# A change to a kernel

A Trainium2 kernel in Tile for eight cores. Each change is traced through the code before it is run; then its result is given, and at the end why.

## The inputs

From the reference program:

~~~python
kernel_name = 'mk_prb_d1_jaxref_r4_fc8c6e'
_drawn_inputs = setup_float32
def setup_float32(seed: int=0):
    np.random.seed(seed)
    _w = jnp.asarray
    def _L0_attn_setup():
        import jax, jax.numpy as jnp
        import numpy as np
        H = 16
        D_IN = 512
        D_H = D_IN // H
        key = jax.random.key(0)
        k1, k2, k3 = jax.random.split(key, 3)
        b, L = (2, 512)
        x = jax.random.normal(k1, (b, L, D_IN), dtype=jnp.float32)
        W_qkv = jax.random.normal(k2, (3 * D_IN, D_IN), dtype=jnp.float32) * D_IN ** (-0.5)
        W_o = jax.random.normal(k3, (D_IN, D_IN), dtype=jnp.float32) * D_IN ** (-0.5)
        return {'x': x, 'W_qkv': W_qkv, 'W_o': W_o}
    _L0_attn_in = _L0_attn_setup()
    def _L0_ffn_setup():
        import jax, jax.numpy as jnp
        import numpy as np
        EPS = 1e-06
        Q_B = 128.0
        def layer_norm(x):
            mean = jnp.mean(x, axis=-1, keepdims=True)
            var = jnp.var(x, axis=-1, keepdims=True)
            return (x - mean) / jnp.sqrt(var + EPS)
        def absmax_quant(x):
            gamma = jnp.max(jnp.abs(x), axis=-1, keepdims=True)
            x_hat = jnp.clip(x * Q_B / gamma, -Q_B + EPS, Q_B - EPS)
            return x_hat * gamma / Q_B
        def ternarize_weights(w):
            gamma = jnp.mean(jnp.abs(w))
            return jnp.sign(jnp.round(w / (gamma + EPS))) * gamma
        def bitlinear(x, w):
            xn = layer_norm(x)
            x_hat = xn + jax.lax.stop_gradient(absmax_quant(xn) - xn)
            w_hat = w + jax.lax.stop_gradient(ternarize_weights(w) - w)
            return jnp.einsum('bsd,od->bso', x_hat, w_hat)
        key = jax.random.key(0)
        k1, k2, k3 = jax.random.split(key, 3)
        B, S, D = (4, 512, 512)
        x = jax.random.normal(k1, (B, S, D), dtype=jnp.float32)
        w_fc = jax.random.normal(k2, (4 * D, D), dtype=jnp.float32) / np.sqrt(D)
        w_proj = jax.random.normal(k3, (D, 4 * D), dtype=jnp.float32) / np.sqrt(4 * D)
        return {'x': x, 'w_fc': w_fc, 'w_proj': w_proj}
    _L0_ffn_in = _L0_ffn_setup()
    _d = {'L0_attn_x': _L0_attn_in['x'], 'L0_attn_W_qkv': _L0_attn_in['W_qkv'], 'L0_attn_W_o': _L0_attn_in['W_o'], 'L0_ffn_w_fc': _L0_ffn_in['w_fc'], 'L0_ffn_w_proj': _L0_ffn_in['w_proj']}
    _x0 = _d['L0_attn_x']
    _d['L0_attn_x'] = jax.random.normal(jax.random.fold_in(jax.random.key(0), 1), (8, 1024, 512), dtype=_x0.dtype)
    del _x0
    return _d
def setup_float32(seed=0):
    import zlib
    import numpy as np
    out = dict(_drawn_inputs(seed))
    spreads = {}
    factors = {}
    for name, (base, spread) in spreads.items():
        noise = np.random.default_rng([zlib.crc32(name.encode()), seed]).standard_normal(out[name].shape)
        drawn = base * np.exp(spread * noise) if base else spread * noise
        out[name] = jnp.asarray(drawn.astype(out[name].dtype))
    for name, factor in factors.items():
        out[name] = (out[name] * factor).astype(out[name].dtype)
    return out
def setup_inputs():
    return {k: jnp.asarray(v).astype(jnp.bfloat16) for k, v in setup_float32(0).items()}
~~~

## The kernel

This version passes the check below.

~~~python
from contextlib import ExitStack
from concourse import bass, mybir
from concourse.libnrt import get_dma_mask_from_physical
from concourse.masks import make_identity
from concourse.replica_groups import CoreAddress, logical_to_physical_core_id
F32, BF16 = mybir.dt.float32, mybir.dt.bfloat16
AF, ALU, AX = mybir.ActivationFunctionType, mybir.AluOpType, mybir.AxisListType
ET = mybir.EngineType
ALL8 = [list(range(8))]
CORES = ("core_a", "core_b", "hbm")
def input_shard_spec():
    return {
        "L0_attn_x": (CORES, None, None),
        "L0_ffn_w_fc": (CORES, None),
        "L0_ffn_w_proj": (None, CORES),
    }
def route(arm, src, dst):
    base = arm.logical - arm.logical % 8
    s = logical_to_physical_core_id(base + src, arm.node_id_4)
    d = logical_to_physical_core_id(base + dst, arm.node_id_4)
    a = CoreAddress.from_physical(d)
    return a.pnc, a.rid, get_dma_mask_from_physical(s, d)
def kernel(tc, ins, outs):
    nc = tc.nc
    x, wqkv, wo = ins["L0_attn_x"], ins["L0_attn_W_qkv"], ins["L0_attn_W_o"]
    wfc, wproj, out = ins["L0_ffn_w_fc"], ins["L0_ffn_w_proj"], outs[0]
    S32 = 32 ** -0.5
    with (
        ExitStack() as stack,
        tc.sbuf_pool(name="per", bufs=1) as per,
        tc.sbuf_pool(name="ov", bufs=1) as ov,
        tc.sbuf_pool(name="wk", bufs=2) as wk,
        tc.psum_pool(name="ps", bufs=3) as ps,
        tc.psum_pool(name="pm", bufs=1) as pm,
        tc.tile_pool(name="dr", bufs=1, space=bass.MemoryType.DRAM) as dr,
        tc.manual_schedule(engines={ET.PE, ET.Activation, ET.DVE, ET.Pool, ET.SP}),
    ):
        x_sb = per.tile([128, 2, 4, 512], BF16, name="x_sb")
        xnT = per.tile([128, 4, 1024], BF16, name="xnT")
        s2b = per.tile([128, 1024], F32, name="s2b")
        woT = per.tile([128, 4, 512], BF16, name="woT")
        wfcA = per.tile([128, 8, 1024], BF16, name="wfcA")
        wpA = per.tile([128, 8, 1024], BF16, name="wpA")
        KT = per.tile([128, 12 * 342], BF16, name="KT")
        V33 = per.tile([128, 32, 4, 33], BF16, name="V33")
        O = per.tile([128, 8, 512], BF16, name="O")
        ident = per.tile([128, 128], BF16, name="ident")
        ones_b = per.tile([128, 128], BF16, name="ones_b")
        ones_f = per.tile([128, 128], F32, name="ones_f")
        mv = per.tile([128, 8, 2], F32, name="mv")
        r1 = per.tile([128, 8], F32, name="r1")
        nmr1 = per.tile([128, 8], F32, name="nmr1")
        s2 = per.tile([128, 8], F32, name="s2")
        s2p = per.tile([128, 2, 8], BF16, name="s2p")
        tmp8 = per.tile([128, 8], F32, name="tmp8")
        part = per.tile([128, 2], F32, name="part")
        partA = per.tile([128, 8, 2], F32, name="partA")
        psm = per.tile([128, 2], F32, name="psm")
        ngam = per.tile([128, 2], F32, name="ngam")
        thr = per.tile([128, 2], F32, name="thr")
        nthr = per.tile([128, 2], F32, name="nthr")
        eps5 = per.tile([128, 1], F32, name="eps5")
        m2 = per.tile([128, 4, 2], F32, name="m2")
        bq = per.tile([128, 4], F32, name="bq")
        negC = per.tile([128, 4], F32, name="negC")
        blk = per.tile([128, 4], BF16, name="blk")
        eps6 = per.tile([128, 1], F32, name="eps6")
        Rb = per.tile([128, 512], F32, name="Rb")
        off = [0]
        def early(shape, name, at=None):
            n = 2
            for s in shape[1:]:
                n *= s
            if at is not None:
                return ov.tile(shape, BF16, name=name, offset=at)
            t = ov.tile(shape, BF16, name=name, offset=off[0])
            off[0] += (n + 31) // 32 * 32
            return t
        wraw = early([128, 12, 512], "wraw")
        wT = early([128, 4, 1536], "wT")
        QN = early([128, 12 * 342], "QN")
        woraw = early([128, 4, 512], "woraw")
        wfraw = early([128, 2, 512], "wfraw")
        wpraw = early([128, 4, 256], "wpraw")
        wfT = early([128, 4, 256], "wfT")
        wpT = early([128, 2, 512], "wpT")
        wfq = early([128, 1024], "wfq", 8192)
        wpq = early([128, 1024], "wpq", 10240)
        Vc = early([128, 32, 128], "Vc", 0)
        sqs = early([128, 2, 1024], "sq")
        dg = early([128, 2, 8, 128], "dg")
        vsb2 = [early([114, 1536], f"vsb{i}") for i in range(2)]
        xr = x[0].rearrange("(jh p a) d -> jh p a d", jh=2, a=4)
        wr = wqkv.rearrange("(et p) d -> p et d", p=128)
        nc.sync.dma_start(out=x_sb[:, 0, 0:2], in_=xr[0, :, 0:2])
        nc.scalar.dma_start(out=x_sb[:, 0, 2:4], in_=xr[0, :, 2:4])
        nc.sync.dma_start(out=wraw[:, 0:4], in_=wr[:, 0:4])
        nc.scalar.dma_start(out=wraw[:, 4:8], in_=wr[:, 4:8])
        nc.sync.dma_start(out=wraw[:, 8:12], in_=wr[:, 8:12])
        nc.sync.dma_start(out=x_sb[:, 1], in_=xr[1])
        nc.sync.dma_start(out=wfraw[:], in_=wfc.rearrange("(k p) d -> p k d", p=128))
        nc.sync.dma_start(out=wpraw[:], in_=wproj.rearrange("(k p) f -> p k f", p=128))
        nc.sync.dma_start(out=woraw[:], in_=wo.rearrange("(k p) d -> p k d", p=128))
        nc.scalar.preload_act_table_set("natural_log_exp_and_others")
        make_identity(nc, ident[:])
        nc.vector.memset(ones_b[:], 1.0)
        nc.vector.memset(ones_f[:], 1.0)
        nc.vector.memset(eps5[:], 1e-5)
        nc.vector.memset(blk[:], 0.0)
        for b in range(4):
            nc.vector.memset(blk[32 * b : 32 * b + 32, b : b + 1], 1.0)
        nc.vector.memset(eps6[:], 1e-6)
        nc.vector.memset(V33[:, :, :, 32:33], 1.0)
        early_ps = [True]
        mi_n, hold = [0], [False]
        def mi(shape, dt, name):
            if early_ps[0]:
                return ps.tile(shape, dt, name=name, tag="s")
            mi_n[0] += 1
            tag = "mb" if hold[0] or mi_n[0] % 2 else "ma"
            return pm.tile(shape, dt, name=name, tag=tag, bufs=1)
        def mm(o, l, r, st, sp):
            nc.tensor.matmul(o, lhsT=l, rhs=r, start=st, stop=sp)
        def copy(eng, o, i):
            if eng is nc.scalar:
                nc.scalar.activation(o, i, AF.Copy)
            else:
                eng.tensor_copy(o, i)
        xn_tiles = {}
        def ln_half(jh, eng):
            c = slice(4 * jh, 4 * jh + 4)
            for a in range(4):
                st = wk.tile([128, 6], F32, name="bst")
                nc.vector.bn_stats(st[:], x_sb[:, jh, a])
                nc.vector.bn_aggr(mv[:, 4 * jh + a], st[:])
            v = mv[:, c, 1]
            nc.scalar.activation(tmp8[:, c], v, AF.Ln, bias=eps5[:])
            nc.scalar.activation(r1[:, c], tmp8[:, c], AF.Exp, scale=-0.5)
            nc.vector.scalar_tensor_tensor(nmr1[:, c], mv[:, c, 0], -1.0, r1[:, c], ALU.mult, ALU.mult)
            for a in range(4):
                t = 4 * jh + a
                xn = wk.tile([128, 512], BF16, name="xn", bufs=4)
                eng.tensor_scalar(xn[:], x_sb[:, jh, a], r1[:, t : t + 1], nmr1[:, t : t + 1], ALU.mult, ALU.add)
                xn_tiles[jh, a] = xn
        def ln2():
            nc.vector.tensor_tensor(s2[:], r1[:], r1[:], ALU.mult)
            nc.vector.tensor_tensor(s2[:], s2[:], mv[:, :, 1], ALU.mult)
            nc.scalar.activation(s2[:], s2[:], AF.Ln, bias=eps6[:])
            nc.scalar.activation(s2[:], s2[:], AF.Exp, scale=-0.5)
            nc.vector.tensor_copy(s2p[:, 0], s2[:])
            nc.vector.tensor_tensor(s2p[:, 1], s2[:], s2p[:, 0], ALU.subtract)
            for i in range(2):
                for jh in range(2):
                    c = slice(4 * jh, 4 * jh + 4)
                    nc.vector.tensor_tensor(dg[:, i, c], ident[:].unsqueeze(1).to_broadcast([128, 4, 128]),
                                            s2p[:, i, c].unsqueeze(2).to_broadcast([128, 4, 128]), ALU.mult)
        def s2bc(jh):
            p = mi([128, 4, 128], F32, "pmb")
            for i in range(2):
                mm(p[:], ones_b[:], dg[:, i, 4 * jh : 4 * jh + 4], i == 0, i == 1)
            nc.vector.tensor_copy(s2b[:].rearrange("q (jh p a) -> q jh a p", jh=2, a=4)[:, jh], p[:])
        def xT(jh, a0, dst, engs, pool=None):
            p = mi([128, 2, 4, 128], BF16, "pmt")
            for i in range(2):
                for dc in range(4):
                    nc.tensor.transpose(p[:, i, dc], xn_tiles[jh, a0 + i][:, dc * 128 : dc * 128 + 128], ident[:])
            d = dst[:].rearrange("q dc (jh p a) -> q jh a dc p", jh=2, a=4)
            for i in range(2):
                copy(engs[i], d[:, jh, a0 + i], p[:, i])
        def wtrans(et0, eng):
            p = mi([128, 2, 4, 128], BF16, "pmw")
            for i in range(2):
                for dc in range(4):
                    nc.tensor.transpose(p[:, i, dc], wraw[:, et0 + i, dc * 128 : dc * 128 + 128], ident[:])
            copy(eng, wT[:].rearrange("q dc (et e) -> q et dc e", e=128)[:, et0 : et0 + 2], p[:])
        bounds = [0, 86, 171, 257, 342]
        qk_eng = [0]
        def qkproj(ch, et0, engs):
            t0, t1 = bounds[ch], bounds[ch + 1]
            n = t1 - t0
            p = mi([128, 2, 2, 86], F32, "pmq")
            for qk in range(2):
                for e in range(2):
                    for dc in range(4):
                        b = 341 * qk
                        mm(p[:, qk, e, :n], wT[:, dc, (et0 + e) * 128 : (et0 + e) * 128 + 128],
                           xnT[:, dc, b + t0 : b + t1], dc == 0, dc == 3)
            for qk, dst in ((0, QN), (1, KT)):
                d = dst[:].rearrange("q (t e) -> q e t", e=12)[:, et0 : et0 + 2, t0:t1]
                copy(engs[qk], d, p[:, qk, :, :n])
        def norms(ch):
            sq = sqs
            nm = wk.tile([128, 2], F32, name="nm", bufs=1)
            dq = wk.tile([128, 2, 128], BF16, name="dq", bufs=1)
            def n1():
                q, k = QN[:, 1024 * ch : 1024 * ch + 1024], KT[:, 4 + 1024 * ch : 1028 + 1024 * ch]
                nc.vector.tensor_tensor(sq[:, 0], q, q, ALU.mult)
                nc.vector.tensor_tensor(sq[:, 1], k, k, ALU.mult)
            def n2():
                p = mi([128, 2, 8, 4], F32, "pmn")
                for i in range(2):
                    for t in range(8):
                        mm(p[:, i, t], sq[:, i, 128 * t : 128 * t + 128], blk[:], True, True)
                nc.vector.tensor_reduce(nm[:], p[:].rearrange("p i t b -> p i (t b)"), AX.X, ALU.max)
                for i in range(2):
                    nc.vector.tensor_scalar(dq[:, i], ident[:], nm[:, i : i + 1], None, ALU.mult)
            def n3():
                p = mi([128, 2, 128], F32, "pmd")
                mm(p[:], ones_b[:], dq[:], True, True)
                nc.vector.tensor_reduce(m2[:, ch], p[:], AX.X, ALU.max)
                e = bq[:, ch : ch + 1]
                nc.vector.tensor_scalar(e, m2[:, ch, 0:1], m2[:, ch, 1:2], 1e-30, ALU.mult, ALU.add)
                nc.scalar.activation(e, e, AF.Ln)
                nc.scalar.activation(e, e, AF.Exp, scale=0.5)
                nc.vector.tensor_scalar(e, e, -1.02 * S32, 70.0, ALU.mult, ALU.add)
                nc.vector.tensor_scalar(negC[:, ch : ch + 1], e, 0.0, None, ALU.min)
                ready.add(ch)
            return n1, n2, n3
        ready = set()
        qd = {}
        QR = {}
        def qstore(ch):
            t = dr.tile([128, 1024], BF16, name=f"qd{ch}")
            nc.sync.dma_start(out=t[:], in_=QN[:, 1024 * ch : 1024 * ch + 1024])
            qd[ch] = t
        def qload(ch, qc):
            t = per.tile([128, 2, 1024], BF16, name="QR", bufs=4)
            src = qd[ch][:].rearrange("(a d) j -> d a j", a=4)
            for rg in range(4):
                nc.sync.dma_start(out=t[32 * rg : 32 * rg + 32], in_=src[:, 2 * qc : 2 * qc + 2])
            QR[ch, qc] = t
        vd = dr.tile([342, 1536], BF16, name="vd")
        vsbs = {}
        def vproj(vt, ec):
            if ec == 0:
                vsbs[vt] = vsb2[vt % 2]
            p = mi([114, 512], F32, "pmv")
            tk = 682 + 114 * vt
            for dc in range(4):
                mm(p[:], xnT[:, dc, tk : tk + 114], wT[:, dc, ec * 512 : ec * 512 + 512], dc == 0, dc == 3)
            nc.vector.tensor_copy(vsbs[vt][:, ec * 512 : ec * 512 + 512], p[:])
            if ec == 2:
                nc.sync.dma_start(out=vd[114 * vt : 114 * vt + 114], in_=vsbs[vt][:])
                h0, h1 = ((0, 10), (10, 20), (20, 32))[vt]
                vf = vd[:].flatten()[1024 : 1024 + 16384 * 32].rearrange("(hh p e) -> p hh e", p=128, e=128)
                nc.sync.dma_start(out=Vc[:, h0:h1], in_=vf[:, h0:h1])
                nc.gpsimd.tensor_copy(V33[:, h0:h1, :, 0:32], Vc[:, h0:h1].rearrange("q h (b d) -> q h b d", b=4))
        Pt = {}
        def step(segs):
            P = per.tile([128, 4, 512], BF16, name="P", bufs=6)
            w = 512 // len(segs)
            h0 = segs[0][1]
            for pair in range(2):
                s = ps.tile([128, 2, 512], F32, name="s", tag="s")
                for n, (c, h, half) in enumerate(segs):
                    q = QR[h // 4, min(c, 1)]
                    jq = 256 * (h % 4) + (128 if c == 3 else 0)
                    j = 4 + 256 * h + 128 * half
                    for i in range(2):
                        b = 2 * pair + i
                        sl = slice(32 * b, 32 * b + 32)
                        rhs = q[sl, :, jq : jq + 256] if c == 0 else q[sl, (0, 0, 1, 1)[c], jq : jq + w]
                        mm(s[:, i, n * w : n * w + w], KT[sl, j : j + 128], rhs, True, True)
                nc.scalar.activation(P[:, 2 * pair : 2 * pair + 2], s[:], AF.Exp, scale=S32, bias=negC[:, h0 // 4 : h0 // 4 + 1])
            for n, (c, h, half) in enumerate(segs):
                Pt[c, h, half] = (P, n * w, w)
        tiles_of = {0: (0, 1, 2, 3), 1: (4, 5), 2: (6,), 3: (7,)}
        def pv(c, hs):
            ts = tiles_of[c]
            p = mi([128, 4, 33], F32, "pmo")
            n = 0
            for h in hs:
                for i in range(len(ts)):
                    for half in range(2):
                        P, o, w = Pt[c, h, half]
                        for b in range(4):
                            mm(p[:, n], P[:, b, o + 128 * i : o + 128 * i + 128], V33[:, 2 * h + half, b],
                               half == 0 and b == 0, half == 1 and b == 3)
                    n += 1
            rl = wk.tile([128, 4, 1], F32, name="rl")
            nc.vector.reciprocal(rl[:, :n], p[:, :n, 32:33])
            if len(hs) == 1:
                o, q, l = O[:, ts[0] : ts[0] + n, 32 * hs[0] : 32 * hs[0] + 32], p[:, :n, 0:32], rl[:, :n]
            else:
                o = O[:, ts[0], 32 * hs[0] : 32 * hs[0] + 32 * n].rearrange("q (h d) -> q h d", h=n)
                q, l = p[:, :n, 0:32], rl[:, :n]
            nc.vector.tensor_tensor(o, q, l.to_broadcast([128, n, 32]), ALU.mult)
        hT = None
        def ffn1(ft, t2):
            r, k = ft // 2, ft % 2
            p = mi([128, 512], F32, "pmf")
            for dc in range(4):
                mm(p[:], wfcA[:, r, dc * 256 + 128 * k : dc * 256 + 128 * k + 128], xnT[:, dc, 512 * t2 : 512 * t2 + 512], dc == 0, dc == 3)
            nc.vector.tensor_tensor(hT[:, ft, 512 * t2 : 512 * t2 + 512], p[:], s2b[:, 512 * t2 : 512 * t2 + 512], ALU.mult)
        AA, VV = (nc.scalar, nc.scalar), (nc.vector, nc.vector)
        ln_half(0, nc.vector)
        for i in range(4):
            wtrans(2 * i, nc.scalar)
        xT(0, 0, xnT, VV)
        xT(0, 2, xnT, VV)
        for i in range(4, 6):
            wtrans(2 * i, nc.scalar)
        for i in range(3):
            qkproj(0, 2 * i, AA)
        ln_half(1, nc.vector)
        for i in range(3, 6):
            qkproj(0, 2 * i, AA)
        qstore(0)
        qload(0, 0)
        n1, n2, n3 = norms(0)
        n1()
        for i in range(3):
            qkproj(1, 2 * i, AA)
        xT(1, 0, xnT, AA)
        n2()
        for i in range(3, 6):
            qkproj(1, 2 * i, AA)
        xT(1, 2, xnT, AA)
        n3()
        qstore(1)
        qload(1, 0)
        for ec in range(3):
            vproj(0, ec)
        nc.vector.tensor_reduce(part[:, 0:1], wfraw[:], AX.XY, ALU.add, apply_absolute_value=True)
        nc.vector.tensor_reduce(part[:, 1:2], wpraw[:], AX.XY, ALU.add, apply_absolute_value=True)
        def g_exchange():
            with tc.collective(replica_groups=ALL8, shared_outs=[partA[:]], sems=1) as cc:
                (rv,) = cc.sems
                inc = cc.remote_dma_broadcast_einops(partA[:], part[:], remote_sem=rv, repeat="R p f -> S p R f")
                cc.wait_inc(rv, inc, acquire=[partA[:]])
        g_exchange()
        def fc_trans():
            p = mi([128, 4, 2, 128], BF16, "pmx")
            for k in range(2):
                for dc in range(4):
                    nc.tensor.transpose(p[:, dc, k], wfraw[:, k, dc * 128 : dc * 128 + 128], ident[:])
            nc.vector.tensor_copy(wfT[:].rearrange("q dc (k f) -> q dc k f", k=2), p[:])
            p = mi([128, 2, 4, 128], BF16, "pmy")
            for k in range(2):
                for oc in range(4):
                    nc.tensor.transpose(p[:, k, oc], wpraw[:, oc, k * 128 : k * 128 + 128], ident[:])
            nc.vector.tensor_copy(wpT[:].rearrange("q k (oc o) -> q k oc o", oc=4), p[:])
        def gamma():
            nc.vector.tensor_reduce(psm[:], partA[:].rearrange("p r f -> p f r"), AX.X, ALU.add)
            p = mi([128, 2], F32, "pmg")
            mm(p[:], ones_f[:], psm[:], True, True)
            nc.vector.tensor_scalar(ngam[:], p[:], -(2.0 ** -20), None, ALU.mult)
            nc.vector.tensor_scalar(thr[:], ngam[:], -0.5, 0.5e-6, ALU.mult, ALU.add)
            nc.vector.tensor_scalar(nthr[:], thr[:], -1.0, None, ALU.mult)
        def ternary(i):
            raw, q, dst = ((wfT, wfq, wfcA), (wpT, wpq, wpA))[i]
            flat = raw[:].rearrange("q a b -> q (a b)")
            pos = wk.tile([128, 1024], BF16, name="pos", bufs=1)
            nc.vector.tensor_scalar(pos[:], flat, thr[:, i : i + 1], None, ALU.is_gt)
            nc.vector.scalar_tensor_tensor(q[:], flat, nthr[:, i : i + 1], pos[:], ALU.is_lt, ALU.subtract)
            with tc.collective(replica_groups=ALL8, shared_outs=[dst[:]], sems=1) as cc:
                (rv,) = cc.sems
                inc = cc.remote_dma_broadcast_einops(dst[:], q[:], remote_sem=rv, repeat="R p f -> S p R f")
                cc.wait_inc(rv, inc, acquire=[dst[:]])
        def wo_trans():
            for k0 in range(0, 4, 2):
                p = mi([128, 2, 4, 128], BF16, "pmz")
                for i in range(2):
                    for dc in range(4):
                        nc.tensor.transpose(p[:, i, dc], woraw[:, k0 + i, dc * 128 : dc * 128 + 128], ident[:])
                nc.vector.tensor_copy(woT[:].rearrange("q dc (k e) -> q k dc e", k=4)[:, k0 : k0 + 2], p[:])
        early_ps[0] = False
        fills = []
        F = lambda c, f: fills.append((c, f))
        def norm_items(ch):
            n1, n2, n3 = norms(ch)
            return [(0, n1), (400, n2), (100, n3)]
        def mix(*cols):
            n = max(map(len, cols))
            for i in range(n):
                for c in cols:
                    if i < len(c):
                        F(*c[i])
        QI = lambda ch: [(750, lambda i=i: qkproj(ch, 2 * i, VV)) for i in range(6)]
        VI = lambda vt: [(1050, lambda ec=ec: vproj(vt, ec)) for ec in range(3)]
        SL = lambda ch: [(0, lambda: (qstore(ch), qload(ch, 0)))]
        mix([(900, fc_trans)] + QI(2)[:4], norm_items(1) + [(100, gamma), (0, lambda: ternary(0))])
        mix(QI(2)[4:] + SL(2) + VI(1), [(0, lambda: ternary(1)), (0, ln2)])
        mix(QI(3), norm_items(2) + [(600, lambda: s2bc(0)), (600, lambda: s2bc(1))])
        mix(SL(3) + VI(2), norm_items(3))
        F(900, wo_trans)
        def start_late():
            nonlocal hT
            hT = ov.tile([128, 16, 1024], BF16, name="hT", offset=0)
        F(0, start_late)
        F(0, lambda: late_tiles())
        F(0, lambda: rsum1())
        for t2 in range(2):
            for ft in range(16):
                F(1050, lambda ft=ft, t2=t2: ffn1(ft, t2))
        done = [0.0]
        def run_fill(target):
            while fills and done[0] < target:
                c, f = fills.pop(0)
                done[0] += c
                f()
        stepsA = [[(0, h, half)] for h in range(16) for half in range(2)]
        stepsB = [[(1, h, 0), (1, h, 1)] for h in range(16)]
        for c in (2, 3):
            stepsB += [[(c, h + i, half) for i in range(2) for half in range(2)] for h in range(0, 16, 2)]
        pend = []
        def after(segs):
            hs = [h for c, h, half in segs if half == 1]
            if hs:
                pend.append((segs[0][0], hs))
        gel = [False]
        def gelu():
            gel[0] = True
            for jh in range(2):
                for g in range(4):
                    v = hT[:, 4 * g : 4 * g + 4, 512 * jh : 512 * jh + 512]
                    nc.scalar.activation(v, v, AF.Gelu, scale=ngam[:, 0:1])
            nc.scalar.preload_act_table_set("natural_log_exp_and_others")
        st_sb = per.tile([128, 8, 2], F32, name="st_sb")
        sc = per.tile([128, 8], F32, name="sc")
        nmu = per.tile([128, 8], F32, name="nmu")
        def late_tiles():
            nonlocal t2b, h2s, hs2, ob
            t2b = ov.tile([128, 8, 512], BF16, name="t2b", offset=32768)
            hs2 = ov.tile([128, 8, 512], BF16, name="hs2", offset=40960)
            ob = [ov.tile([128, 512], BF16, name=f"ob{i}", offset=49152 + 1024 * i) for i in range(2)]
            h2s = ov.tile([128, 16, 512], BF16, name="h2", offset=51200)
        t2b = h2s = hs2 = ob = None
        def h_tok(ft, jh, a):
            return hT[:, ft, 512 * jh + a : 512 * jh + 512 : 4]
        def fold(jh, k):
            v = hT[:, :, 512 * jh : 512 * jh + 512]
            A = nc.vector.tensor_tensor
            if k < 8:
                A(h2s[:, 2 * k : 2 * k + 2], v[:, 2 * k : 2 * k + 2], v[:, 2 * k : 2 * k + 2], ALU.mult)
            elif k < 12:
                g = 2 * (k - 8)
                A(h2s[:, g : g + 2], h2s[:, g : g + 2], h2s[:, 8 + g : 10 + g], ALU.add)
                A(hs2[:, g : g + 2], v[:, g : g + 2], v[:, 8 + g : 10 + g], ALU.add)
            else:
                A(h2s[:, 0:4], h2s[:, 0:4], h2s[:, 4:8], ALU.add)
                A(hs2[:, 0:4], hs2[:, 0:4], hs2[:, 4:8], ALU.add)
        def stats(jh):
            p = mi([128, 4, 2], F32, "pms")
            for a in range(4):
                for i, src in enumerate((hs2, h2s)):
                    for g in range(4):
                        mm(p[:, a, i : i + 1], src[:, g, a:512:4], ones_b[:, 0:1], g == 0, g == 3)
            nc.vector.tensor_scalar(st_sb[:, 4 * jh : 4 * jh + 4], p[:], 1.0 / 2048, None, ALU.mult)
        def stats_fin2(jh):
            c = slice(4 * jh, 4 * jh + 4)
            mu, ms = st_sb[:, c, 0], st_sb[:, c, 1]
            t = tmp8[:, c]
            nc.vector.tensor_scalar(nmu[:, c], mu, -1.0, None, ALU.mult)
            nc.vector.tensor_tensor(t, mu, mu, ALU.mult)
            nc.vector.tensor_tensor(t, ms, t, ALU.subtract)
            nc.vector.tensor_scalar(t, t, 0.0, None, ALU.max)
            nc.scalar.activation(t, t, AF.Ln, bias=eps6[:])
            nc.scalar.activation(sc[:, c], t, AF.Exp, scale=-0.5)
            nc.vector.tensor_scalar(sc[:, c], sc[:, c], ngam[:, 1:2], None, ALU.mult)
        def rsum1():
            v = wpA[:].rearrange("q r (k o) -> q (r k) o", k=2)
            w = hs2[:]
            nc.gpsimd.tensor_tensor(w, v[:, 0:8], v[:, 8:16], ALU.add)
            for n in (4, 2, 1):
                nc.gpsimd.tensor_tensor(w[:, 0:n], w[:, 0:n], w[:, n : 2 * n], ALU.add)
        def rsum2():
            p = mi([128, 512], F32, "pmr")
            mm(p[:], ones_b[:], hs2[:, 0], True, True)
            nc.vector.tensor_copy(Rb[:], p[:])
        yp = {}
        ysb = {}
        def ffn2(t, part_, tag="ma"):
            a, jh = t // 2, t % 2
            if part_ == 0:
                yp[t] = pm.tile([128, 512], F32, name="yp", tag=tag, bufs=1)
                hold[0] = True
            p = yp[t]
            for ft in range(4 * part_, 4 * part_ + 4):
                mm(p[:], h_tok(ft, jh, a), wpA[:, ft // 2, (ft % 2) * 512 : (ft % 2) * 512 + 512], ft == 0, ft == 15)
            if part_ == 3:
                hold[0] = False
                c = 4 * jh + a
                u = wk.tile([128, 512], F32, name="u", bufs=4)
                nc.vector.tensor_copy(u[:], p[:])
                yp[t] = u
        def comb(t):
            a, jh = t // 2, t % 2
            c, u = 4 * jh + a, yp[t]
            nc.vector.scalar_tensor_tensor(u[:], Rb[:], nmu[:, c : c + 1], u[:], ALU.mult, ALU.add)
            merge(t, lambda o, base: nc.vector.scalar_tensor_tensor(o, u[:], sc[:, c : c + 1], base, ALU.mult, ALU.add), ("f",))
        parts = {t: set() for t in range(8)}
        def merge(t, add, got):
            a, jh = t // 2, t % 2
            base = t2b[:, t] if parts[t] else x_sb[:, jh, a]
            parts[t].update(got)
            if len(parts[t]) < 5:
                add(t2b[:, t], base)
                return
            o = ob[t % 2]
            add(o[:], base)
            send(t, o)
        oTs = {}
        def otrans(t, d0, d1):
            p = mi([128, 4, 128], BF16, "pmot")
            for dc in range(d0, d1):
                nc.tensor.transpose(p[:, dc], O[:, t, dc * 128 : dc * 128 + 128], ident[:])
            oT = wk.tile([128, 4, 128], BF16, name="oT", bufs=3)
            nc.vector.tensor_copy(oT[:, d0:d1], p[:, d0:d1])
            oTs[t] = oT
        def oproj(t, d0, d1):
            a, jh = t // 2, t % 2
            oT = oTs[t]
            q = mi([128, 512], F32, "pmop")
            for dc in range(d0, d1):
                mm(q[:], oT[:, dc], woT[:, dc], dc == d0, dc == d1 - 1)
            merge(t, lambda o, base: nc.vector.tensor_tensor(o, q[:], base, ALU.add), range(d0, d1))
        def send(t, ob_):
            a, jh = t // 2, t % 2
            rv = col.sems[t]
            for arm in tc.SwitchCoreId([ET.Pool, ET.SP], n=128):
                me = arm.logical % 8
                pnc, rid, mask = route(arm, me, 0)
                col.remote_dma(gd[t, me], ob_[:], remote_sem=rv, pid=pnc, routing_id=rid, dma_engine_mask=mask)
                if me == 0:
                    n = sum(bin(route(arm, q, 0)[2]).count("1") for q in range(8))
                    col.wait_inc(rv, n, acquire=[gd[t]])
                    nc.sync.dma_start(out=o_t[a, jh], in_=gd[t])
        gd = nc.dram_tensor("gath", [8, 8, 128, 512], BF16)
        o_t = out.rearrange("r (jh p a) d -> a jh r p d", jh=2, a=4)
        col = None
        def open_gather():
            nonlocal col
            col = stack.enter_context(tc.collective(replica_groups=ALL8, shared_outs=[gd[:]], sems=8))
        def OP(t, d0=0, d1=4):
            F(100 * (d1 - d0), lambda: otrans(t, d0, d1))
            F(262 * (d1 - d0), lambda: oproj(t, d0, d1))
        late_c = []
        F(300, rsum2)
        F(0, gelu)
        F(0, open_gather)
        def first_pair():
            for pt in range(4):
                for a in range(2):
                    ffn2(2 * a, pt, ("ma", "mb")[a])
        F(8400, first_pair)
        for t in range(4):
            OP(t)
        order = [(0, 1), (1, 1), (2, 0), (2, 1), (3, 0), (3, 1)]
        ops = []
        for a, jh in order:
            ops += [(1050, lambda t=2 * a + jh, pt=pt: ffn2(t, pt)) for pt in range(4)]
        side = []
        for jh in range(2):
            side += [(0, lambda jh=jh, k=k: fold(jh, k)) for k in range(13)]
            side += [(300, lambda jh=jh: stats(jh)), (0, lambda jh=jh: stats_fin2(jh))]
            side += [(0, lambda t=2 * a + jh: comb(t)) for a in range(2)]
        for k, it in enumerate(ops):
            F(*it)
            for _ in range(2 if k >= 2 else 1):
                if side:
                    F(*side.pop(0))
            if k % 4 == 3 and k >= 11:
                a, jh = order[k // 4]
                late_c.append(2 * a + jh)
            if not side:
                while late_c:
                    t = late_c.pop(0)
                    F(0, lambda t=t: comb(t))
        GEL = 13000
        tot = sum(c for c, _ in fills)
        rate = (tot + 3000 - GEL) / 62
        done[0] = 0.0
        steps = stepsA + stepsB
        for i, segs in enumerate(steps):
            c, h = segs[0][:2]
            while (h // 4, min(c, 1)) not in QR or h // 4 not in ready:
                if c:
                    qload(h // 4, 1)
                else:
                    cc, f = fills.pop(0)
                    done[0] += cc
                    f()
            g0 = gel[0]
            step(segs)
            run_fill(rate * (i + 0.5) + GEL * g0)
            while pend and i >= 5:
                pv(*pend.pop(0))
            after(segs)
            run_fill(rate * (i + 1) + GEL * g0)
            if i == 32 + 17:
                for t in (4, 5):
                    OP(t)
            if i == 32 + 25:
                OP(6)
            if i == 32 + 30:
                OP(7, 0, 3)
        run_fill(1e18)
        while pend:
            pv(*pend.pop(0))
        OP(7, 3, 4)
        run_fill(1e18)
        stack.close()
~~~

## The check

Each version is built for the chip and then run in the instruction-level simulator with its race detector on. The run must end, and the outputs must be finite and agree with the reference within bounds. A version can fail by a data race, a semaphore race, a deadlock, NaN or inf, wrong values, a read of memory that it has not written, or a refusal by the build. The simulator fills memory that was never written with NaN and refuses most reads of bytes that still belong to an earlier tile. Tile gives a tile its slot at its first write; tiles of one tag take their slots in the order in which the code first writes them, while other ready work may be reordered; a deadlock over slots is found when the kernel is built.

## Change 1, to the kernel above

~~~diff
--- before.py
+++ after.py
@@ -78,18 +78,18 @@
             return t
         wraw = early([128, 12, 512], "wraw")
         wT = early([128, 4, 1536], "wT")
-        QN = early([128, 12 * 342], "QN")
         woraw = early([128, 4, 512], "woraw")
         wfraw = early([128, 2, 512], "wfraw")
         wpraw = early([128, 4, 256], "wpraw")
-        wfT = early([128, 4, 256], "wfT")
-        wpT = early([128, 2, 512], "wpT")
-        wfq = early([128, 1024], "wfq", 8192)
-        wpq = early([128, 1024], "wpq", 10240)
-        Vc = early([128, 32, 128], "Vc", 0)
+        QN = early([128, 12 * 342], "QN")
+        Vc = early([128, 32, 128], "Vc")
         sqs = early([128, 2, 1024], "sq")
-        dg = early([128, 2, 8, 128], "dg")
         vsb2 = [early([114, 1536], f"vsb{i}") for i in range(2)]
+        wfT = early([128, 4, 256], "wfT", 0)
+        wpT = early([128, 2, 512], "wpT", 2048)
+        wfq = early([128, 1024], "wfq", 4096)
+        wpq = early([128, 1024], "wpq", 6144)
+        dg = early([128, 2, 8, 128], "dg", 8192)
         xr = x[0].rearrange("(jh p a) d -> jh p a d", jh=2, a=4)
         wr = wqkv.rearrange("(et p) d -> p et d", p=128)
         nc.sync.dma_start(out=x_sb[:, 0, 0:2], in_=xr[0, :, 0:2])
@@ -112,12 +112,12 @@
         nc.vector.memset(eps6[:], 1e-6)
         nc.vector.memset(V33[:, :, :, 32:33], 1.0)
         early_ps = [True]
-        mi_n, hold = [0], [False]
+        mi_n, hold = [0], [None]
         def mi(shape, dt, name):
             if early_ps[0]:
                 return ps.tile(shape, dt, name=name, tag="s")
             mi_n[0] += 1
-            tag = "mb" if hold[0] or mi_n[0] % 2 else "ma"
+            tag = {"ma": "mb", "mb": "ma"}[hold[0]] if hold[0] else ("ma", "mb")[mi_n[0] % 2]
             return pm.tile(shape, dt, name=name, tag=tag, bufs=1)
         def mm(o, l, r, st, sp):
             nc.tensor.matmul(o, lhsT=l, rhs=r, start=st, stop=sp)
@@ -231,14 +231,14 @@
             QR[ch, qc] = t
         vd = dr.tile([342, 1536], BF16, name="vd")
         vsbs = {}
-        def vproj(vt, ec):
+        def vproj(vt, ec, eng=None):
             if ec == 0:
                 vsbs[vt] = vsb2[vt % 2]
             p = mi([114, 512], F32, "pmv")
             tk = 682 + 114 * vt
             for dc in range(4):
                 mm(p[:], xnT[:, dc, tk : tk + 114], wT[:, dc, ec * 512 : ec * 512 + 512], dc == 0, dc == 3)
-            nc.vector.tensor_copy(vsbs[vt][:, ec * 512 : ec * 512 + 512], p[:])
+            copy(eng or nc.vector, vsbs[vt][:, ec * 512 : ec * 512 + 512], p[:])
             if ec == 2:
                 nc.sync.dma_start(out=vd[114 * vt : 114 * vt + 114], in_=vsbs[vt][:])
                 h0, h1 = ((0, 10), (10, 20), (20, 32))[vt]
@@ -291,7 +291,7 @@
             p = mi([128, 512], F32, "pmf")
             for dc in range(4):
                 mm(p[:], wfcA[:, r, dc * 256 + 128 * k : dc * 256 + 128 * k + 128], xnT[:, dc, 512 * t2 : 512 * t2 + 512], dc == 0, dc == 3)
-            nc.vector.tensor_tensor(hT[:, ft, 512 * t2 : 512 * t2 + 512], p[:], s2b[:, 512 * t2 : 512 * t2 + 512], ALU.mult)
+            nc.vector.tensor_tensor(hT[:, t2, ft], p[:], s2b[:, 512 * t2 : 512 * t2 + 512], ALU.mult)
         AA, VV = (nc.scalar, nc.scalar), (nc.vector, nc.vector)
         ln_half(0, nc.vector)
         for i in range(4):
@@ -320,9 +320,9 @@
         qstore(1)
         qload(1, 0)
         for ec in range(3):
-            vproj(0, ec)
-        nc.vector.tensor_reduce(part[:, 0:1], wfraw[:], AX.XY, ALU.add, apply_absolute_value=True)
-        nc.vector.tensor_reduce(part[:, 1:2], wpraw[:], AX.XY, ALU.add, apply_absolute_value=True)
+            vproj(0, ec, nc.scalar)
+        for i, raw in enumerate((wfraw, wpraw)):
+            nc.scalar.activation(sqs[:, 0], raw[:].rearrange("q a b -> q (a b)"), AF.Abs, accum_out=part[:, i : i + 1])
         def g_exchange():
             with tc.collective(replica_groups=ALL8, shared_outs=[partA[:]], sems=1) as cc:
                 (rv,) = cc.sems
@@ -386,7 +386,7 @@
         F(900, wo_trans)
         def start_late():
             nonlocal hT
-            hT = ov.tile([128, 16, 1024], BF16, name="hT", offset=0)
+            hT = ov.tile([128, 2, 16, 512], BF16, name="hT", offset=0)
         F(0, start_late)
         F(0, lambda: late_tiles())
         F(0, lambda: rsum1())
@@ -413,7 +413,7 @@
             gel[0] = True
             for jh in range(2):
                 for g in range(4):
-                    v = hT[:, 4 * g : 4 * g + 4, 512 * jh : 512 * jh + 512]
+                    v = hT[:, jh, 4 * g : 4 * g + 4]
                     nc.scalar.activation(v, v, AF.Gelu, scale=ngam[:, 0:1])
             nc.scalar.preload_act_table_set("natural_log_exp_and_others")
         st_sb = per.tile([128, 8, 2], F32, name="st_sb")
@@ -427,12 +427,12 @@
             h2s = ov.tile([128, 16, 512], BF16, name="h2", offset=51200)
         t2b = h2s = hs2 = ob = None
         def h_tok(ft, jh, a):
-            return hT[:, ft, 512 * jh + a : 512 * jh + 512 : 4]
+            return hT[:, jh, ft, a:512:4]
         def fold(jh, k):
-            v = hT[:, :, 512 * jh : 512 * jh + 512]
+            v = hT[:, jh]
             A = nc.vector.tensor_tensor
             if k < 8:
-                A(h2s[:, 2 * k : 2 * k + 2], v[:, 2 * k : 2 * k + 2], v[:, 2 * k : 2 * k + 2], ALU.mult)
+                nc.gpsimd.tensor_tensor(h2s[:, 2 * k : 2 * k + 2], v[:, 2 * k : 2 * k + 2], v[:, 2 * k : 2 * k + 2], ALU.mult)
             elif k < 12:
                 g = 2 * (k - 8)
                 A(h2s[:, g : g + 2], h2s[:, g : g + 2], h2s[:, 8 + g : 10 + g], ALU.add)
@@ -458,6 +458,7 @@
             nc.scalar.activation(t, t, AF.Ln, bias=eps6[:])
             nc.scalar.activation(sc[:, c], t, AF.Exp, scale=-0.5)
             nc.vector.tensor_scalar(sc[:, c], sc[:, c], ngam[:, 1:2], None, ALU.mult)
+            st_ok.add(jh)
         def rsum1():
             v = wpA[:].rearrange("q r (k o) -> q (r k) o", k=2)
             w = hs2[:]
@@ -474,21 +475,31 @@
             a, jh = t // 2, t % 2
             if part_ == 0:
                 yp[t] = pm.tile([128, 512], F32, name="yp", tag=tag, bufs=1)
-                hold[0] = True
+                hold[0] = tag
             p = yp[t]
             for ft in range(4 * part_, 4 * part_ + 4):
                 mm(p[:], h_tok(ft, jh, a), wpA[:, ft // 2, (ft % 2) * 512 : (ft % 2) * 512 + 512], ft == 0, ft == 15)
             if part_ == 3:
-                hold[0] = False
+                hold[0] = None
                 c = 4 * jh + a
                 u = wk.tile([128, 512], F32, name="u", bufs=4)
-                nc.vector.tensor_copy(u[:], p[:])
                 yp[t] = u
-        def comb(t):
+                if jh in st_ok:
+                    comb(t, p)
+                else:
+                    nc.vector.tensor_copy(u[:], p[:])
+                    raw.append(t)
+        st_ok, raw = set(), []
+        def comb_raw(jh):
+            for t in [t for t in raw if t % 2 == jh][:1]:
+                raw.remove(t)
+                comb(t)
+        def comb(t, src=None):
             a, jh = t // 2, t % 2
             c, u = 4 * jh + a, yp[t]
-            nc.vector.scalar_tensor_tensor(u[:], Rb[:], nmu[:, c : c + 1], u[:], ALU.mult, ALU.add)
+            nc.vector.scalar_tensor_tensor(u[:], Rb[:], nmu[:, c : c + 1], (src or u)[:], ALU.mult, ALU.add)
             merge(t, lambda o, base: nc.vector.scalar_tensor_tensor(o, u[:], sc[:, c : c + 1], base, ALU.mult, ALU.add), ("f",))
+            yp[t] = None
         parts = {t: set() for t in range(8)}
         def merge(t, add, got):
             a, jh = t // 2, t % 2
@@ -535,7 +546,6 @@
         def OP(t, d0=0, d1=4):
             F(100 * (d1 - d0), lambda: otrans(t, d0, d1))
             F(262 * (d1 - d0), lambda: oproj(t, d0, d1))
-        late_c = []
         F(300, rsum2)
         F(0, gelu)
         F(0, open_gather)
@@ -544,29 +554,28 @@
                 for a in range(2):
                     ffn2(2 * a, pt, ("ma", "mb")[a])
         F(8400, first_pair)
-        for t in range(4):
-            OP(t)
+        for t in range(5):
+            if t < 4:
+                F(250, lambda t=t: otrans(t, 0, 4))
+            if t > 0:
+                F(1050, lambda t=t: oproj(t - 1, 0, 4))
         order = [(0, 1), (1, 1), (2, 0), (2, 1), (3, 0), (3, 1)]
         ops = []
-        for a, jh in order:
-            ops += [(1050, lambda t=2 * a + jh, pt=pt: ffn2(t, pt)) for pt in range(4)]
+        for n, (a, jh) in enumerate(order):
+            ops += [(1050, lambda t=2 * a + jh, pt=pt, n=n: ffn2(t, pt, ("ma", "mb")[n % 2])) for pt in range(4)]
         side = []
         for jh in range(2):
-            side += [(0, lambda jh=jh, k=k: fold(jh, k)) for k in range(13)]
+            side += [(0, lambda jh=jh: [fold(jh, k) for k in range(8)])]
+            side += [None] * 5 if jh == 0 else []
+            side += [(0, lambda jh=jh, k=k: fold(jh, k)) for k in range(8, 13)]
             side += [(300, lambda jh=jh: stats(jh)), (0, lambda jh=jh: stats_fin2(jh))]
-            side += [(0, lambda t=2 * a + jh: comb(t)) for a in range(2)]
-        for k, it in enumerate(ops):
+            side += [(0, lambda jh=jh: comb_raw(jh))] * 2
+        for it in ops:
             F(*it)
-            for _ in range(2 if k >= 2 else 1):
-                if side:
-                    F(*side.pop(0))
-            if k % 4 == 3 and k >= 11:
-                a, jh = order[k // 4]
-                late_c.append(2 * a + jh)
-            if not side:
-                while late_c:
-                    t = late_c.pop(0)
-                    F(0, lambda t=t: comb(t))
+            if side and (s := side.pop(0)):
+                F(*s)
+        for s in side:
+            F(*s)
         GEL = 13000
         tot = sum(c for c, _ in fills)
         rate = (tot + 3000 - GEL) / 62
@@ -589,8 +598,10 @@
             after(segs)
             run_fill(rate * (i + 1) + GEL * g0)
             if i == 32 + 17:
-                for t in (4, 5):
-                    OP(t)
+                F(250, lambda: otrans(4, 0, 4))
+                F(250, lambda: otrans(5, 0, 4))
+                F(1050, lambda: oproj(4, 0, 4))
+                F(1050, lambda: oproj(5, 0, 4))
             if i == 32 + 25:
                 OP(6)
             if i == 32 + 30:
~~~

### Trace

1. Hunks, in order.
 - `early` layout: QN, Vc, sq and vsb move to later offsets; wfT, wpT, wfq, wpq and dg are placed at 0..12288.
 - `mi`/`hold`: `hold` carries a tag name, and mi takes the other one of "ma"/"mb".
 - `vproj`: engine argument; the copy out of PSUM may run on ScalarE.
 - hT shape becomes [128, 2, 16, 512] in ffn1, start_late, gelu, h_tok and fold.
 - `part` is computed by two ScalarE Abs activations with `accum_out`, scratch `sqs[:, 0]`.
 - fold k < 8 goes to GpSimd.
 - `stats_fin2` adds jh to `st_ok`; ffn2 part 3 either calls `comb(t, p)` or copies to u and appends t to `raw`; `comb_raw(jh)` drains one entry.
 - otrans/oproj staggering; ops alternate tags; `side` is rebuilt with one item per op; `late_c` is gone.
 - At i == 49, OP for t = 4, 5 is split by hand.

2. Layout in bytes. wraw 0..12288, wT ..24576, woraw ..28672, wfraw ..30720, wpraw ..32768, QN 8208 rounded to 8224 ..40992, Vc ..49184, sq ..53280, vsb ..56352 and ..59424. wfT 0..2048, wpT ..4096, wfq ..6144, wpq ..8192, dg ..12288 all lie inside wraw. Is wraw still read then? Its only reader is `wtrans`, issued in the early phase; fc_trans, ternary and ln2 are in fills. Closed. The late hT 0..32768 covers wT, woraw, wfraw and wpraw; their last readers (vproj(2), wo_trans, fc_trans) precede `F(0, start_late)`. t2b 32768..40960 and hs2 40960..49152 fall on QN and Vc, last used in the chunk-3 items before rsum1. Peak stays h2 at 51200 + 16384 = 67584, as before. Closed.

3. Abs activations. `sqs[:, 0]` is [128,1024]; wfraw and wpraw flatten to 1024 each. The earlier reader of sqs is n2 of norms(0), already issued; the next writer is n1 of norms(1), in fills. Tile orders both. The Trainium skill's page on ScalarE activation tables says the accumulator output adds the fp32 results along the free dim, so bf16 scratch does not round gamma, and its companion page lists abs as filler in every set. The value equals the old reduction. Closed.

4. Name `raw`. The early loop binds `raw` in kernel scope to a tile; later `st_ok, raw = set(), []` rebinds it before any fill runs ffn2. ternary has its own local `raw`. Closed.

5. hT indexing. ffn1 writes `hT[:, t2, ft]`, 512 columns; h_tok reads `hT[:, jh, ft, a:512:4]`, 128 columns; token 512*jh + a + 4*p maps as before. gelu's v is [128,4,512]. fold's v is [128,16,512], matching h2s slices. The GpSimd multiply has only SBUF operands, which is legal. Closed.

6. PSUM tags. first_pair: `ffn2(0,0,"ma")`, then `ffn2(2,0,"mb")`; no mi call inside. Both part-3 calls set `hold[0] = None`. In ops, n = 0 uses "ma" with mi on "mb", n = 1 the reverse. Each mi tile has all its accesses within its own function, and each yp ends with its part 3. The tags alone close.

7. The schedule of side against ops. The jh = 0 list is: index 0 folds 0..7; indices 1..5 None; 6..10 folds 8..12; 11 stats(0); 12 stats_fin2(0); 13 and 14 comb_raw(0). The jh = 1 list is: 15 folds 0..7; 16..20 folds 8..12; 21 stats(1); 22 stats_fin2(1); 23 and 24 comb_raw(1). There are 25 items for 24 ops, one popped after each op, so index k follows op k; index 24 comes from the trailing loop.

8. When does each t reach part 3? first_pair gives t = 0 and 2. Ops 0..3 give t = 1 (op 3), t = 3 at op 7, t = 4 at op 11, t = 5 at op 15, t = 6 at op 19, t = 7 at op 23. `st_ok` receives 0 only after op 12 and 1 after op 22. At op 11 the test `if jh in st_ok` for t = 4 (jh = 0) is therefore false, and t = 4 takes the copy branch. t = 5 at op 15 also takes it. t = 6 and t = 7 comb directly.

9. Slots of `u`. The line is `u = wk.tile([128, 512], F32, name="u", bufs=4)`. Copies into u before op 11: t = 0, 2, 1, 3, which fills the four slots. A slot is released only after every access of its tile, and `comb(0)` reads and writes u of t = 0. comb(0) is called by comb_raw(0) at index 13, after op 13. At op 11 `nc.vector.tensor_copy(u[:], p[:])` for t = 4 is the first write of a fifth u. It must wait for u of t = 0, whose last accesses come later on the same VectorE.

10. Can the wait be met? The kernel runs under `tc.manual_schedule` with ET.DVE in its set, which by its name keeps VectorE in code order. Then the copy for t = 4 heads the queue and comb(0) sits behind it, as do the VectorE steps of stats_fin2(0) that comb(0) needs. The cycle is: copy of t = 4 waits for release of u of t = 0; that release waits for comb(0); comb(0) waits for the copy to leave the queue. Nothing outside breaks it: folds, oproj's merge and otrans never release a u.

11. Was 4 enough before? In the old loop two side items went out per op from k = 2, so after op k about 2k had gone; combs of t = 0 and 2 (indices 15, 16) were out by op 8, before op 11. At op 15 the live u tiles were 1, 3, 4, 5, exactly four. By op 17 the side list was empty and `late_c` drained t = 4 and 5. The count 4 thus fitted the old pacing, and the new pacing exceeds it by one.

12. A second fault, should the first be escaped. Raw entries for jh = 0 are 0, 2, 4, but comb_raw(0) is called twice and takes `[:1]` each time, draining 0 and 2. For jh = 1 the entries are 1, 3, 5 and 5 remains. With `late_c` removed, nothing combs t = 4 or 5. `parts[4]` and `parts[5]` stay at 4 of 5, so `send` is never called for them, and the output rows `o_t[2, 0]` and `o_t[2, 1]` are never stored. Unwritten memory holds NaN.

13. Remaining places. The direct `comb(t, p)` reads one PSUM operand and an SBUF Rb, writing SBUF, within the limit of one PSUM tensor input. oT has bufs=3; in the stagger at most two are live. The split at i == 49 keeps t = 4 and 5 live together, also two. Both close.

14. Weighing. Step 9's slot cycle is met when the kernel is built, ahead of any run. Step 12's missing output would show only if the builder let comb(0) pass the blocked copy. Neither depends on timing of the data. The forecast is a deadlock over the slots of `u`, with NaN in the output as the fallback.

Verdict before the run: it deadlocks (chance of passing: 2 in 100).

### Result

The version deadlocked.

~~~text
concourse.bass_interp.DeadlockException: Deadlock detected!
Tile u_2930 (needed by I-2931, InstTensorCopy from kernel.py::490) is waiting for a slot of tag 'u' (without tag= or offset=, a tile's tag is its name) of pool 'wk' (bufs=4); all of that tag's slots are held by u_2479, u_2485, u_2650, u_2788.
Tile pms_2952 (needed by I-2953, InstMatmult from kernel.py::123) is waiting for a slot of tag 'ma' of pool 'pm' (bufs=1); all of that tag's slots are held by yp_2812.
If the tiles on a line above must be live at the same time, raise bufs= for their tag or give some of them another tag.
Core 0, ins I-2950, InstReciprocal from kernel.py::281 deadlocked waiting for instruction I-2931, InstTensorCopy from kernel.py::490 to start in instruction I-2950
Core 0, ins I-2951, InstTensorTensor from kernel.py::287 deadlocked waiting for instruction I-2950, InstReciprocal from kernel.py::281 to complete in instruction I-2951
Core 0, ins I-2954, InstMatmult from kernel.py::123 deadlocked waiting for instruction I-2953, InstMatmult from kernel.py::123 to start in instruction I-2954
Core 0, ins I-2955, InstMatmult from kernel.py::123 deadlocked waiting for instruction I-2954, InstMatmult from kernel.py::123 to start in instruction I-2955
Core 0, ins I-2959, InstMatmult from kernel.py::123 deadlocked waiting for instruction I-2958, InstMatmult from
~~~

## Trying a fix

Step 9 found it: `u_2930`, wanted by copy I-2931 for t = 4, is the fifth `u`; `u_2479`, `u_2485`, `u_2650`, `u_2788` hold `bufs=4`. `pms_2952` merely waits for `yp_2812`. A repair supplies a fifth slot, within nearly full SBUF, and step 12's missing combs.

~~~diff
--- before.py
+++ after.py
@@ -483,5 +483,5 @@
                 hold[0] = None
                 c = 4 * jh + a
-                u = wk.tile([128, 512], F32, name="u", bufs=4)
+                u = wk.tile([128, 512], F32, name="u", tag="pos" if t == 4 else "u", bufs=1 if t == 4 else 4)
                 yp[t] = u
                 if jh in st_ok:
@@ -492,5 +492,5 @@
         st_ok, raw = set(), []
         def comb_raw(jh):
-            for t in [t for t in raw if t % 2 == jh][:1]:
+            for t in [t for t in raw if t % 2 == jh][:2]:
                 raw.remove(t)
                 comb(t)
~~~

Tile t = 4 takes the 2048-byte slot of `pos`, idle since `ternary(1)`, so no space is added. Tag `u` then holds at most four: 0, 2, 1, 3; later 1, 3, 5 with 6 or 7. Two calls drain 0, 2, 4, and two drain 1, 3, 5, so every t reaches five parts and is sent. Remaining risks are the truth test in `(src or u)` and faults the deadlock hid, such as the Abs accumulation; both seem small. Chance of passing: 83 in 100.

The patched version passed the check.

The run shows on the simulator that the two hunks together are enough; the patched version was not run on a chip. The patch cures the fault: t = 4 borrows the idle slot of `pos`, and six deferred combs leave in four calls. No run tested either hunk alone. It gives up one comb per call and ties the slot to `t == 4`, so another pacing could overfill `u` again. Issuing `stats(0)`, `stats_fin2(0)` and the first comb before op 11 should also free a slot in time, but t = 5 would still need the wider drain or one more `comb_raw(1)` call.

## Why change 1 failed

Tile frees a slot only after its tile's last user. Under `tc.manual_schedule` VectorE keeps code order, so a copy that waits for a slot blocks a later comb that would free it. Before the change two side items per op put that comb ahead of the fifth `u`. The second rule is a count: each raw entry must be drained once, or its t never reaches five parts and is never sent; for t = 4 to 7 `late_c` used to ensure this.

On a chip. The build stops while the instructions are being ordered, so no program exists and nothing reaches a chip.

The trace in hindsight. Forecast right, by the real cause. Steps 7 to 9 decided it: index 13 against op 11, and the fifth `u`.

Step 11 is false in "were out by op 8". After op 8 sixteen items had gone, indices 0 to 15, so t = 2's comb at index 16 came with op 9, still before op 11. Step 1 is false in that vsb moves: its two tiles start at 53280 and 56352 in both layouts, since sq now lies where dg lay. Nothing rested on it.

Step 10 rested on a guess ("by its name"); in the message the reciprocal of `pv` waits for the copy to start, which bears it out. Steps 6 and 10 did not name the second wait, on "ma", which follows from the same copy.

Step 12's leftover t = 4 and 5 recounts correctly, but no run showed it. The patched version removes it by draining up to two entries per call.

To carry over. When a change repaces deferred work on an engine kept in code order, list at each new allocation of a tag which tiles are still live and the index of the item that ends each one, and compare the count with `bufs`. Also count the drain calls against the entries they must drain.
